# PSUM bank selection for the dense expert pass of the last batch element, interleaved with the sorted-expert loop

A Trainium2 kernel in raw Bass, reviewed for correctness before it was run.

## The reference

~~~python
import numpy as np
import jax
import jax.numpy as jnp
def _softmax(x, axis=-1):
    return jax.nn.softmax(x, axis=axis)
def _gelu(x):
    return jax.nn.gelu(x, approximate=True)
def _silu(x):
    return jax.nn.silu(x)
def _sigmoid(x):
    return jax.nn.sigmoid(x)
def _layernorm(x, axis=-1, eps=1e-05):
    m = jnp.mean(x, axis=axis, keepdims=True)
    v = jnp.var(x, axis=axis, keepdims=True)
    return (x - m) / jnp.sqrt(v + eps)
def _scatter_add(tgt, idx, src, axis=0):
    return tgt.at[idx].add(src)
def _segment_sum(src, seg, n):
    return jax.ops.segment_sum(src, seg, n)
kernel_name = 'mk_adaln_d1_jaxref_r8_597daf'
def setup_inputs(seed: int=0):
    np.random.seed(seed)
    _w = jnp.asarray
    def _L0_attn_setup():
        import jax, jax.numpy as jnp
        import numpy as np
        import math
        NUM_BUCKETS = 32
        MAX_DISTANCE = 128
        N_HEAD = 16
        HEAD_DIM = 64
        HIDDEN = 128
        def _rel_buckets(S):
            half = NUM_BUCKETS // 2
            max_exact = half // 2
            coeff = (half - max_exact) / math.log(MAX_DISTANCE / max_exact)
            pos = jnp.arange(S, dtype=jnp.int32)
            rel = pos[None, :] - pos[:, None]
            arel = jnp.abs(rel)
            base = jnp.where(rel > 0, half, 0)
            distant = max_exact + (jnp.log(jnp.maximum(arel, 1).astype(jnp.float32) / max_exact) * coeff).astype(jnp.int32)
            distant = jnp.minimum(distant, half - 1)
            return base + jnp.where(arel < max_exact, arel, distant)
        key = jax.random.key(seed)
        k1, k2, k3, k4 = jax.random.split(key, 4)
        B, S = (2, 256)
        std = 1.0 / math.sqrt(HIDDEN)
        x = jax.random.normal(k1, (B, S, HIDDEN), dtype=jnp.float32)
        emb_weight = jax.random.normal(k2, (NUM_BUCKETS, N_HEAD), dtype=jnp.float32) * 0.5
        qkv_w = jax.random.normal(k3, (3 * N_HEAD * HEAD_DIM, HIDDEN), dtype=jnp.float32) * std
        o_w = jax.random.normal(k4, (HIDDEN, N_HEAD * HEAD_DIM), dtype=jnp.float32) * std
        return {'x': x, 'emb_weight': emb_weight, 'qkv_w': qkv_w, 'o_w': o_w}
    _L0_attn_in = _L0_attn_setup()
    def _L0_ffn_setup():
        import jax, jax.numpy as jnp
        import numpy as np
        NUM_EXPERTS = 160
        TOP_K = 8
        ROUTED_SCALE = 2.5
        HIDDEN = 128
        INTER = 64
        key = jax.random.key(seed)
        ks = jax.random.split(key, 7)
        B, S = (1, 256)
        return {'hidden_states': jax.random.normal(ks[0], (B, S, HIDDEN), dtype=jnp.float32), 'router_w': jax.random.normal(ks[1], (NUM_EXPERTS, HIDDEN), dtype=jnp.float32) * 0.02, 'expert_bias': jnp.zeros((NUM_EXPERTS,), dtype=jnp.float32), 'w_gate': jax.random.normal(ks[2], (NUM_EXPERTS, INTER, HIDDEN), dtype=jnp.float32) * 0.02, 'w_down': jax.random.normal(ks[3], (NUM_EXPERTS, HIDDEN, INTER), dtype=jnp.float32) * 0.02, 'w_gate_shared': jax.random.normal(ks[4], (INTER, HIDDEN), dtype=jnp.float32) * 0.02, 'w_down_shared': jax.random.normal(ks[5], (HIDDEN, INTER), dtype=jnp.float32) * 0.02}
    _L0_ffn_in = _L0_ffn_setup()
    _L0_c = _w((lambda *s: np.random.randn(*s).astype(np.float32) * 0.05)(4, 128))
    _L0_wmod = _w((lambda *s: np.random.randn(*s).astype(np.float32) * 0.05)(128, 6 * 128) * 128 ** (-0.5))
    _d = {'L0_attn_x': _L0_attn_in['x'], 'L0_attn_emb_weight': _L0_attn_in['emb_weight'], 'L0_attn_qkv_w': _L0_attn_in['qkv_w'], 'L0_attn_o_w': _L0_attn_in['o_w'], 'L0_ffn_router_w': _L0_ffn_in['router_w'], 'L0_ffn_expert_bias': _L0_ffn_in['expert_bias'], 'L0_ffn_w_gate': _L0_ffn_in['w_gate'], 'L0_ffn_w_down': _L0_ffn_in['w_down'], 'L0_ffn_w_gate_shared': _L0_ffn_in['w_gate_shared'], 'L0_ffn_w_down_shared': _L0_ffn_in['w_down_shared'], 'L0_c': _L0_c, 'L0_wmod': _L0_wmod}
    _x0 = _d['L0_attn_x']
    _d['L0_attn_x'] = jax.random.normal(jax.random.fold_in(jax.random.key(seed), 1), (4, 512, 128), dtype=_x0.dtype)
    del _x0
    return _d
def reference(L0_attn_x, L0_attn_emb_weight, L0_attn_qkv_w, L0_attn_o_w, L0_ffn_router_w, L0_ffn_expert_bias, L0_ffn_w_gate, L0_ffn_w_down, L0_ffn_w_gate_shared, L0_ffn_w_down_shared, L0_c, L0_wmod):
    def _L0_attn_ref(x, emb_weight, qkv_w, o_w):
        import jax, jax.numpy as jnp
        import numpy as np
        import math
        NUM_BUCKETS = 32
        MAX_DISTANCE = 128
        N_HEAD = 16
        HEAD_DIM = 64
        HIDDEN = 128
        def _rel_buckets(S):
            half = NUM_BUCKETS // 2
            max_exact = half // 2
            coeff = (half - max_exact) / math.log(MAX_DISTANCE / max_exact)
            pos = jnp.arange(S, dtype=jnp.int32)
            rel = pos[None, :] - pos[:, None]
            arel = jnp.abs(rel)
            base = jnp.where(rel > 0, half, 0)
            distant = max_exact + (jnp.log(jnp.maximum(arel, 1).astype(jnp.float32) / max_exact) * coeff).astype(jnp.int32)
            distant = jnp.minimum(distant, half - 1)
            return base + jnp.where(arel < max_exact, arel, distant)
        B, S, D = x.shape
        qkv = x @ qkv_w.T
        qkv = qkv.reshape(B, S, 3, N_HEAD, HEAD_DIM)
        q = qkv[:, :, 0].transpose(0, 2, 1, 3)
        k = qkv[:, :, 1].transpose(0, 2, 1, 3)
        v = qkv[:, :, 2].transpose(0, 2, 1, 3)
        bias = emb_weight[_rel_buckets(S)]
        bias = bias.transpose(2, 0, 1)[None]
        scale = HEAD_DIM ** (-0.5)
        scores = jnp.einsum('bhqd,bhkd->bhqk', q, k) * scale + bias
        attn = jax.nn.softmax(scores, axis=-1)
        a = jnp.einsum('bhqk,bhkd->bhqd', attn, v)
        a = a.transpose(0, 2, 1, 3).reshape(B, S, N_HEAD * HEAD_DIM)
        return a @ o_w.T
    def _L0_ffn_ref(hidden_states, router_w, expert_bias, w_gate, w_down, w_gate_shared, w_down_shared):
        import jax, jax.numpy as jnp
        import numpy as np
        NUM_EXPERTS = 160
        TOP_K = 8
        ROUTED_SCALE = 2.5
        HIDDEN = 128
        INTER = 64
        B, S, H = hidden_states.shape
        x = hidden_states.reshape(-1, H)
        T = x.shape[0]
        logits = x @ router_w.T + expert_bias[None, :]
        probs = jax.nn.sigmoid(logits)
        top_w, top_idx = jax.lax.top_k(probs, TOP_K)
        top_w = top_w / (jnp.sum(top_w, axis=-1, keepdims=True) + 1e-09)
        top_w = top_w * ROUTED_SCALE
        combine = jnp.zeros((T, NUM_EXPERTS), dtype=x.dtype)
        combine = combine.at[jnp.arange(T)[:, None], top_idx].set(top_w)
        h1 = jax.nn.silu(jnp.einsum('th,eih->eti', x, w_gate))
        h1w = h1 * combine.T[:, :, None]
        routed = jnp.einsum('eti,ehi->th', h1w, w_down)
        shared = jax.nn.silu(x @ w_gate_shared.T) @ w_down_shared.T
        return (routed + shared).reshape(B, S, H)
    x = L0_attn_x
    mod = (_silu(L0_c) @ L0_wmod).reshape(L0_c.shape[0], 6, 1, -1)
    sa, ca, ga, sb, cb, gb = (mod[:, 0], mod[:, 1], mod[:, 2], mod[:, 3], mod[:, 4], mod[:, 5])
    ga = (2 * (ga >= 0) - 1) * jnp.maximum(jnp.abs(ga), 0.25)
    gb = (2 * (gb >= 0) - 1) * jnp.maximum(jnp.abs(gb), 0.25)
    h = _layernorm(x, axis=-1) * (1 + ca) + sa
    x = x + ga * _L0_attn_ref(h, L0_attn_emb_weight, L0_attn_qkv_w, L0_attn_o_w)
    h = _layernorm(x, axis=-1) * (1 + cb) + sb
    x = x + gb * _L0_ffn_ref(h, L0_ffn_router_w, L0_ffn_expert_bias, L0_ffn_w_gate, L0_ffn_w_down, L0_ffn_w_gate_shared, L0_ffn_w_down_shared)
    return x
_drawn_inputs = setup_inputs
def setup_inputs(seed=0):
    import zlib
    import numpy as np
    out = dict(_drawn_inputs(seed))
    spreads = {'L0_ffn_expert_bias': (0.0, 0.8)}
    factors = {'L0_attn_emb_weight': 2.717,
     'L0_ffn_router_w': 8.0,
     'L0_ffn_w_gate': 8.0,
     'L0_ffn_w_down': 8.0,
     'L0_ffn_w_gate_shared': 8.0,
     'L0_ffn_w_down_shared': 8.0}
    for name, (base, spread) in spreads.items():
        noise = np.random.default_rng([zlib.crc32(name.encode()), seed]).standard_normal(out[name].shape)
        drawn = base * np.exp(spread * noise) if base else spread * noise
        out[name] = jnp.asarray(drawn.astype(out[name].dtype))
    for name, factor in factors.items():
        out[name] = (out[name] * factor).astype(out[name].dtype)
    return out
~~~

## The kernel before

This version failed with a data race:

~~~text
PsumBankConflict: PSUM bank conflict (core 0): DVE READ(ps) and the earlier PE WRITE(ps) both use PSUM bank 2, partitions 0-31, and nothing orders them: the earlier instruction is PE instruction #2525 and engine DVE is only synchronized with PE instructions through #2518. Two engines may not access one 2048-byte PSUM bank within the same 32-partition quadrant at the same time, reads included and whether or not their bytes overlap (here partitions 0-63 on PE and 0-127 on DVE): the bank is one single-ported RAM per partition and the hardware does not arbitrate. On trn2 the NEFF runs to completion and NRT reports TRAINIUM_NC_ERROR_TYPE_PSUM_COLLISION (NRT_EXEC_COMPLETED_WITH_ERR, code 1004), a colliding read can return corrupted data and a colliding Activation or DVE write is mostly dropped; measured for every pairing of a PE write, an Activation read or write and a DVE read or write in one block, clean across quadrants and across banks. Order the two with a semaphore wait, or put them on different banks. (neuron-cc's scheduler fences such pairs, in a pass concourse does not run; Tile serializes the accesses to each PSUM bank.)
Prior Instruction I-6092 :  PE Matmult out=[dt.float32@ps_set+1408:[[4096, 64], [1, 128]]] in=[dt.float32@v_sb_set+768:[[2048, 128], [1, 128]], dt.float32@PT_set+384:[[8192, 128], [1, 64]]] start_tensor_calc=True stop_tensor_calc=True tile_size=(128, 64) tile_position=(0, 0) 
[cut]
~~~

Parts that the change does not touch are left out, as marked.

~~~python
import math
from contextlib import ExitStack
import numpy as np
import concourse.bass as bass
from concourse import mybir
from concourse.alu_op_type import AluOpType as ALU
F32 = mybir.dt.float32
F32R = mybir.dt.float32r
I32 = mybir.dt.int32
U32 = mybir.dt.uint32
ACT = mybir.ActivationFunctionType
AX = mybir.AxisListType
P = 128
B, S, D = 4, 512, 128
H, HD = 16, 64
NBUCKET, MAXDIST = 32, 128
E, I, TOPK = 160, 64, 8
ROUTED = 2.5
LN_EPS, SUM_EPS = 1e-5, 1e-9
T = B * S
QT = S // P
NT = T // P
HPAIRS = H // 2
UNITS = 2 * QT
STRIP = 2 * S - P
QKV = 3 * H * HD
HIGH, LOW = 0, 1
PASSES = ((HIGH, HIGH), (HIGH, LOW), (LOW, HIGH))
BANK_PROJ, BANK_S, BANK_T, BANK_O, BANK_Y = 0, 2, 4, 6, 7
BLOCK = 128
STEP = 8
# ... lines 32 to 37 left out
SORTED = 3
LAST = B - 1
TILES = QT * SORTED
GROUPS = ((0, 1), (2,))
EXTRA = tuple(-(-worst_extra(S * len(g)) // STEP) * STEP for g in GROUPS)
BLOCKS = tuple(E + extra for extra in EXTRA)
KNOWN_STEPS, CHOSEN_STEPS = E // STEP, sum(EXTRA) // STEP
GROUP_STEPS = tuple(blocks // STEP for blocks in BLOCKS)
NSTEPS = sum(GROUP_STEPS)
CHOSEN = (5, 8, 11, 14, 17, 20, 23, 26, 32, 38, 43, 48)
# ... lines 48 to 59 left out
STEPS = step_blocks()
NX, NCHOSEN, NY, NGATHER = 4, 4, 3, 2
LATE = (0, 1, 2, 3, 14, 15, 16, 17)
RANK_UNIT = 512
FILLS = {2: 1, 3: 1, 4: 0, 5: 0, 6: 1, 7: 2, 8: 1, 9: 1}
LAST_FILLS = {2: 1, 3: 1, 4: 1, 5: 2}
XT, GATE, DOWN = (0, 1), (2, 3), 4
SCATTERS = QT * TOPK
PAIRS = E // 2
ALONE = 2
BEHIND = NSTEPS - ALONE
COMBINED = (34, 36, 39, 42, 44, 47, 49, 51)
BETWEEN = (BEHIND + 11, BEHIND + 18, BEHIND + 25)
DENSE_BANKS, SUM_BANK = (6, 2, 3), 7
NROWS, NDENSE, DENSE_AHEAD = 4, 3, 2
MODULATE_BANK, LOGIT_BANKS, COMB_BANKS = 6, (7, 6), (6, 7)
SHARED_BANKS = (2, 3, 4)
BEFORE_BANKS, OWNER_BANK = (4, 5), 5
ON_POOL, ON_ACT, ON_DVE = 0, 1, 2
FIRST_SCATTER, SECOND_SCATTER = 2 * HPAIRS + 5, 3 * HPAIRS + 4
# ... lines 80 to 93 left out
NORMALISED = normalised_counts()
def adaln_block(nc, x, emb, qkv_t, o_t, router_t, expert_bias, gate_shared_t,
                down_shared_t, c_t, wmod, bucket_onehot, identity, route_table, block_iota, expert_rows, known_rows, zero_rows,
                out):
    G = HPAIRS * UNITS
    PAIR_STACKED = 4 * 16
    STACKED = PAIR_STACKED * HPAIRS // 2
    bias_rows = nc.dram_tensor("bias_rows", [H, 2 * S], F32, kind="Internal").ap()
    sorted_rows = tuple(nc.dram_tensor(f"sorted_rows{g}", [BLOCK * BLOCKS[g], D], F32, kind="Internal").ap()
                        for g in range(len(GROUPS)))
    late_rows = nc.dram_tensor("late_rows", [P, len(LATE) * 1024], F32, kind="Internal").ap()
    comb_rows = nc.dram_tensor("comb_rows", [E, S], F32, kind="Internal").ap()
    block_rows = tuple(rows.rearrange("(r w) d -> r w d", w=w) for rows, w in zip(sorted_rows, BLOCKS))
    ctx = ExitStack()
    with ctx:
        def sb(name, shape, dt=F32):
            return ctx.enter_context(nc.sbuf_tensor(name, shape, dt))
        def sem(name):
            return ctx.enter_context(nc.semaphore(name))
        ps = ctx.enter_context(nc.psum_tensor("ps", [P, 8, 512], F32))
# ... lines 114 to 120 left out
        PT = sb("PT", [P, 2, 2 * QT * S])
# ... lines 122 to 186 left out
        MASKS_AT = (1, 2, 3)
# ... lines 188 to 206 left out
        combT, combT2 = woT_flat[:, 0:S], woT_flat[0:E - P, S:2 * S]
        dense = tuple(strips[:, at:at + S] for at in (4608, 13312, 13824))
        spread = tuple(t.rearrange("p (k s) -> p k s", k=2) for t in (
            qk_flat[:, 0:1024], qk_flat[:, 1024:2048], k_low[:, :, :].rearrange("p l s -> p (l s)").bitcast(F32),
            hcur[:, :, :].rearrange("p l s -> p (l s)").bitcast(F32)))
# ... lines 212 to 249 left out
        s_comb, s_ctr, s_cev, s_cst = sem("combine"), sem("combine_transposed"), sem("combine_copied"), sem("combine_stored")
        s_spread = [sem(f"weights_spread{r}") for r in range(NROWS)]
        s_dgate, s_dsilu, s_dweigh, s_ddown = sem("dense_gated"), sem("dense_silu"), sem("dense_weighted"), sem("dense_down")
        s_dy, s_dytr, s_dfin = sem("dense_scaled"), sem("dense_transposed"), sem("dense_added")
# ... lines 254 to 265 left out
        QKV_STEPS = (0, 2, 4, 1, 3, 5)
        FIRST_ORDER = (0, 3, 1, 2)
        FIRST_BANKS = (BANK_S, BANK_O, BANK_Y, BANK_T + 1)
# ... lines 269 to 276 left out
        MODULATED, ROWS = 1, 2
# ... lines 278 to 282 left out
        def known(k):
            if k < 16:
                return s_known[k // 4], 64
            return (s_known[4], 32) if k < 18 else (s_known[k - 13], 16)
        def dense_bank(p):
            return DENSE_BANKS[0] if p < BEHIND else DENSE_BANKS[p % 3]
        def normalised(b, g):
            engine, count = NORMALISED[b * G + g]
# ... lines 291 to 294 left out
        def _(sp):
# ... lines 296 to 402 left out
            def load_spread(i):
                if i >= NROWS:
                    sp.wait_ge(s_dweigh, 2 * (i - NROWS) + 2)
                for half in range(2):
                    of = comb_rows[4 * i + half:4 * i + half + 1, :]
                    src = bass.AP(of.tensor, of.offset, [[0, I], [2 * S, 2], [1, S]])
                    sp.dma_start(spread[i % NROWS][half * I:(half + 1) * I, :, :], src).then_inc(s_spread[i % NROWS], 16)
            sp.wait_ge(s_ttr, B * G)
            sp.dma_start(iota, block_iota).then_inc(ld["iota"], 16)
# ... lines 412 to 432 left out
            spreads = iter(range(PAIRS // 2))
            for i in range(NROWS):
                load_spread(next(spreads))
            for s in range(NSTEPS):
# ... lines 437 to 460 left out
        def _(pe):
# ... lines 462 to 845 left out
            def dense_gate(p):
                k, j = divmod(p, STEP // 2)
                bank = dense_bank(p)
                pe.wait_ge(*known(k))
                if p < BEHIND:
# ... lines 851 to 859 left out
            def dense_down(p):
                k, j = divmod(p, STEP // 2)
                pe.wait_ge(s_dweigh, p + 1)
                nc.tensor.matmul(ps[:, SUM_BANK, :], known_weights[k][:, STEP * I + j * D:STEP * I + (j + 1) * D],
                                 dense[p % NDENSE], start=False, stop=p == PAIRS - 1,
                                 skip_group_check=True).then_inc(s_ddown, 1)
            transpose_blocks(0)
# ... lines 867 to 889 left out
        def _(act):
# ... lines 891 to 1019 left out
            def dense_silu(p):
                act.wait_ge(s_dgate, p + 1)
                inner = ps[:, dense_bank(p), :]
                nc.scalar.activation(inner, inner, ACT.Silu).then_inc(s_dsilu, 1)
            copy_probs(B - 1, HPAIRS - 1, 4)
# ... lines 1025 to 1137 left out
        def _(dve):
# ... lines 1139 to 1264 left out
                nc.vector.tensor_tensor(x_b, x_b, ps[:, BANK_Y, :], ALU.add).then_inc(s_x2, 1)
            def moments(b):
                dve.wait_ge(s_stats, b + 1)
                for n in range(QT * b, QT * (b + 1)):
                    last = nc.vector.bn_aggr(mv[:, n, :], stats[:, n, :])
                last.then_inc(s_aggr, 1)
            def variance_eps(b):
                tiles = slice(QT * b, QT * (b + 1))
                dve.wait_ge(s_aggr, b + 1)
                nc.vector.tensor_scalar_add(mv[:, tiles, 1], mv[:, tiles, 1], LN_EPS).then_inc(s_var2, 1)
            def norm2(b, tiles):
                dve.wait_ge(s_rstd2, b + 1)
                for t in tiles:
                    n = QT * b + t
                    last = nc.vector.tensor_scalar(rows[:, n, :], x_all[:, b, t * D:(t + 1) * D], mv[:, n, 0:1],
                                                   rstd[:, n:n + 1], ALU.subtract, ALU.mult)
                if tiles[-1] == QT - 1:
                    last.then_inc(xn_done, 1)
            def mark(ins):
                steps[0] += 1
                ins.then_inc(dve_step, 1)
            def settled():
                dve.wait_ge(dve_step, steps[0])
            def top(b, t):
                dve.wait_ge(s_sig, b + 1)
                mark(nc.vector.max(wts[:, QT * b + t, :], probs[b][:, t, :]))
            def index_top(b, t):
                settled()
                mark(nc.vector.max_index(topi[:, QT * b + t, :], wts[:, QT * b + t, :], probs[b][:, t, :]))
            def replace_top(b, t):
                settled()
                mark(nc.vector.match_replace(probs[b][:, t, :], wts[:, QT * b + t, :], probs[b][:, t, :], -1.0))
            def mask(b):
                settled()
                dve.wait_ge(ld["hcur"], 16 * min(b + 1, B - 1))
                nc.vector.tensor_scalar(masks[b], probs[b], 0.0, float(RANK_UNIT), ALU.is_lt, ALU.mult).then_inc(s_mask, 1)
            def sum_top(b):
                tiles = slice(QT * b, QT * (b + 1))
                settled()
                then(nc.vector.tensor_reduce(tsum[:, 0, tiles], wts[:, tiles, :], AX.X, ALU.add))
                mark(nc.vector.tensor_scalar_add(tsum[:, 0, tiles], tsum[:, 0, tiles], SUM_EPS))
            def scale_top(b):
                tiles = slice(QT * b, QT * (b + 1))
                settled()
                then(nc.vector.reciprocal(tsum[:, 1, tiles], tsum[:, 0, tiles]))
                mark(nc.vector.scalar_tensor_tensor(
                    out=wts[:, tiles, :], in0=wts[:, tiles, :], scalar=ROUTED,
                    in1=tsum[:, 1, tiles].rearrange("p (n o) -> p n o", o=1).broadcast_to([P, QT, TOPK]),
                    op0=ALU.mult, op1=ALU.mult))
            def count_blocks(b):
                counts = block_counts[b]
                dve.wait_ge(s_mask, b + 1)
                dve.wait_ge(s_for_dve, routed(b, COUNTED))
                ins = nc.vector.tensor_scalar(counts, ps[:, dve_bank[0], 0:2 * P], float(-RANK_UNIT), 0.0, ALU.add, ALU.max)
                ins.then_inc(s_by_dve, 1)
                dve.wait_ge(s_by_dve, routed(b, COUNTED))
                then(nc.vector.tensor_scalar(counts, counts, 16, None, ALU.arith_shift_right))
                to = fresh[b].rearrange("p h n -> p (h n)")
                if not first_of(b):
                    nc.vector.tensor_copy(to, counts).then_inc(s_fresh, 1)
                    return
                had = fresh[0].rearrange("p h n -> p (h n)").bitcast(F32)
                nc.vector.tensor_tensor(to, counts, had, ALU.subtract).then_inc(s_fresh, 1)
            def sum_masks(b):
                settled()
                then(nc.vector.tensor_tensor(masks[b][:, 0:2, :], masks[b][:, 0:2, :].bitcast(F32),
                                             masks[b][:, 2:4, :].bitcast(F32), ALU.add))
                nc.vector.tensor_tensor(masks[b][:, 0, :], masks[b][:, 0, :].bitcast(F32),
                                        masks[b][:, 1, :].bitcast(F32), ALU.add).then_inc(s_sums, 1)
            def set_bases(b):
                bank = dve_bank[0]
                dve.wait_ge(s_for_dve, routed(b, BASED))
                if not first_of(b):
                    nc.vector.tensor_copy(first_past[b], ps[:, bank, 0:E]).then_inc(s_by_dve, 1)
                    return
                had = ps[:, bank, E:2 * E]
                old, past, differs, threshold = (second[:, j, :] for j in range(4))
                dve.wait_ge(s_by_dve, routed(0, BASED))
                then(nc.vector.scalar_tensor_tensor(out=old, in0=had, scalar=0.0, in1=first_past[0], op0=ALU.is_gt,
                                                    op1=ALU.mult))
                row = base_row[32 * b:32 * b + 1, :]
                nc.vector.tensor_tensor(row, old[32 * b:32 * b + 1, :], row.bitcast(F32), ALU.add).then_inc(s_base1, 1)
                mark(nc.vector.tensor_copy(past, had))
                then(nc.vector.tensor_scalar(threshold, had, 1.0, float(BLOCK * RANK_UNIT), ALU.add, ALU.mult))
                ins = nc.vector.tensor_tensor(past, ps[:, bank, 0:E], past, ALU.subtract)
                ins.then_inc(s_by_dve, 1)
                dve.wait_ge(s_by_dve, routed(b, BASED))
                mark(nc.vector.tensor_tensor(differs, past, old, ALU.subtract))
            def add_expert_bias(b, half, bank):
                dve.wait_ge(s_logits, 2 * b + half + 1)
                if b == 0 and half == 0:
                    dve.wait_ge(ld["small"], 64)
                settled()
                nc.vector.tensor_tensor(
                    probs[b][:, 2 * half:2 * half + 2, :], ps[:, bank, 0:2 * E].rearrange("p (n e) -> p n e", e=E),
                    bias_all[:, :].rearrange("p (o e) -> p o e", o=1).broadcast_to([P, 2, E]), ALU.add).then_inc(s_added, 1)
            def place(b, half):
                ranked = ps[:, dve_bank[0], 0:2 * E].rearrange("p (n e) -> p n e", e=E)
                to = keys[b][:, 2 * half:2 * half + 2, :]
                def over(row):
                    return row.rearrange("p (o e) -> p o e", o=1).broadcast_to([P, 2, E])
                dve.wait_ge(s_for_dve, routed(b, RANKED0 + half))
                settled()
                if not first_of(b):
                    dve.wait_ge(s_by_dve, routed(b, BASED))
                    then(nc.vector.scalar_tensor_tensor(out=to, in0=ranked, scalar=float(BLOCK * RANK_UNIT),
                                                        in1=over(first_past[b]), op0=ALU.is_ge, op1=ALU.mult))
                else:
                    then(nc.vector.tensor_tensor(to, ranked, over(second[:, 3, :]), ALU.is_ge))
                    then(nc.vector.tensor_tensor(to, to, over(second[:, 2, :]), ALU.mult))
                nc.vector.tensor_tensor(to, to, ranked, ALU.add).then_inc(s_by_dve, 1)
            def keep_keys(b, half):
                to = keys[b][:, 2 * half:2 * half + 2, :]
                dve.wait_ge(s_by_dve, routed(b, RANKED0 + half))
                mark(nc.vector.scalar_tensor_tensor(out=to, in0=to, scalar=1.0 / RANK_UNIT,
                                                    in1=masks[b][:, 2 * half:2 * half + 2, :].bitcast(F32),
                                                    op0=ALU.mult, op1=ALU.mult))
            def top_keys(b, t):
                settled()
                mark(nc.vector.max(key8[:, QT * b + t, :], keys[b][:, t, :]))
            def decode(b):
                tiles, c = slice(QT * b, QT * (b + 1)), code[b]
                settled()
                flat = key8[:, tiles, :].rearrange("p n k -> p (n k)")
                then(nc.vector.tensor_scalar_add(c[:, 0, :], flat, -1.0))
                nc.vector.tensor_scalar(c[:, 1, :], c[:, 0, :], RANK_UNIT - 1, None, ALU.bitwise_and).then_inc(dve_step, 1)
                nc.vector.tensor_scalar(c[:, 2, :], c[:, 0, :], 16, None, ALU.arith_shift_right).then_inc(dve_step, 1)
                nc.vector.tensor_scalar(c[:, 3, :], c[:, 0, :], 9, BLOCK - 1, ALU.arith_shift_right,
                                        ALU.bitwise_and).then_inc(dve_step, 1)
                steps[0] += 3
            def destinations(b):
                tiles, c = slice(QT * b, QT * (b + 1)), code[b]
                settled()
                then(nc.vector.tensor_tensor(c[:, 1, :], c[:, 1, :], c[:, 2, :], ALU.add))
                nc.vector.scalar_tensor_tensor(
                    out=dest[:, tiles, :].rearrange("p n k -> p (n k)"), in0=c[:, 3, :],
                    scalar=float(BLOCKS[group_of(b)]), in1=c[:, 1, :], op0=ALU.mult, op1=ALU.add).then_inc(s_dest, 1)
            def index_keys(b, t):
                settled()
                nc.vector.max_index(found[b][:, t, :], key8[:, QT * b + t, :], keys[b][:, t, :]).then_inc(s_indexed, 1)
            def match_weights(b):
                tiles = slice(QT * b, QT * (b + 1))
                shape = [P, QT, TOPK, TOPK]
                settled()
                dve.wait_ge(s_indexed, QT * (b + 1))
                then(nc.vector.tensor_tensor(
                    same[b], found[b].rearrange("p n (j o) -> p n j o", o=1).broadcast_to(shape),
                    topi[:, tiles, :].rearrange("p n (o k) -> p n o k", o=1).broadcast_to(shape), ALU.is_equal))
                then(nc.vector.tensor_tensor(
                    same[b], same[b], wts[:, tiles, :].rearrange("p n (o k) -> p n o k", o=1).broadcast_to(shape), ALU.mult))
                nc.vector.tensor_reduce(wts[:, tiles, :], same[b], AX.X, ALU.add).then_inc(s_matched, 1)
            def compare_blocks():
                dve.wait_ge(s_cex, 1)
                dve.wait_ge(ld["iota"], 16)
                dve.wait_ge(s_v, B * HPAIRS)
                for bank, of in zip(BEFORE_BANKS, (slice(0, 2), slice(2, 3))):
                    to = inside[:, of, :, :].rearrange("p k h n -> p (k h) n")
                    many = 2 * (of.stop - of.start)
                    nc.vector.tensor_tensor(
                        to, ps[:, bank, 0:many * P].rearrange("p (k n) -> p k n", n=P),
                        iota.rearrange("p (o n) -> p o n", o=1).broadcast_to([P, many, P]), ALU.is_le).then_inc(s_ind, 1)
            def copy_owners():
                found_at = tuple(ps[0:1, OWNER_BANK, (2 + g) * P:(2 + g) * P + EXTRA[g]] for g in range(len(GROUPS)))
                dve.wait_ge(s_own, 1)
                settled()
                mark(nc.vector.tensor_scalar(owner_f[:, 0, 0:EXTRA[0]], found_at[0], E + 0.5, float(-E), ALU.is_gt, ALU.mult))
                then(nc.vector.tensor_scalar_add(owner_f[:, 2, 0:EXTRA[0]], found_at[0], -1.0))
                then(nc.vector.tensor_tensor(owner[:, 0:EXTRA[0]], owner_f[:, 0, 0:EXTRA[0]], owner_f[:, 2, 0:EXTRA[0]],
                                             ALU.add))
                nc.vector.tensor_scalar_add(owner[:, EXTRA[0]:sum(EXTRA)], found_at[1], -1.0).then_inc(s_owner, 1)
            def add_shared(b):
                dve.wait_ge(s_sd, b + 1)
                dve.wait_ge(s_mrowc, 1)
                if b >= 1:
                    dve.wait_ge(s_base, b)
                then(nc.vector.tensor_tensor(scaled.rearrange("p (t d) -> p t d", d=D),
                                             ps[:, SHARED_BANKS[2], :].rearrange("p (t d) -> p t d", d=D),
                                             gb_rows[:, b:b + 1, :].broadcast_to([P, QT, D]), ALU.mult))
                nc.vector.tensor_tensor(x_all[:, b, :], x_all[:, b, :], scaled, ALU.add).then_inc(s_base, 1)
            def combine_all_experts():
                for t in range(QT):
                    top(LAST, t)
                for t in range(QT):
                    settled()
                    mark(nc.vector.match_replace(comb[:, t, :], wts[:, QT * LAST + t, :], probs[LAST][:, t, :], 0.0))
                sum_top(LAST)
                tiles = slice(QT * LAST, NT)
                settled()
                mark(nc.vector.reciprocal(tsum[:, 1, tiles], tsum[:, 0, tiles]))
                then(nc.vector.tensor_tensor(comb, probs[LAST], comb, ALU.subtract))
                nc.vector.scalar_tensor_tensor(
                    out=comb, in0=comb, scalar=ROUTED,
                    in1=tsum[:, 1, tiles].rearrange("p (n o) -> p n o", o=1).broadcast_to([P, QT, E]),
                    op0=ALU.mult, op1=ALU.mult).then_inc(s_comb, 1)
            def weigh(p):
                i = p // 2
                dve.wait_ge(s_dsilu, p + 1)
                dve.wait_ge(s_spread[i % NROWS], 32 * (i // NROWS + 1))
                if p >= NDENSE:
                    dve.wait_ge(s_ddown, p - NDENSE + 1)
                nc.vector.tensor_tensor(dense[p % NDENSE], ps[:, DENSE_BANKS[p % 3], :], spread[i % NROWS][:, p % 2, :],
                                        ALU.mult).then_inc(s_dweigh, 1)
            def pair(b, n, final=False):
                now, before = b - 1, b - 2
                dve_bank[0] = BANK_PROJ + n % 2
                add_bias(b, n, 0)
                add_bias(b, n, 1)
                if n == 0:
                    first_low(1)
                    qk_low(b, 1)
                if n == 2 and b >= 1:
                    update_x(b - 1)
                    new_statistics(b - 1)
                if n >= 2:
                    copy_o(b, n - 2)
                if n >= 1:
                    copy_probs(b, n - 1, 5)
                invert_sums(b, n, 0)
                if now >= 0 and n == 7:
                    top(now, 2)
                    top(now, 3)
                    index_top(now, 0)
                elif now >= 0 and n == 8:
                    mask(now)
                if before >= 0 and n == 3:
                    top_keys(before, 0)
                elif before >= 0 and n == 4:
                    top_keys(before, 2)
                elif before >= 0 and n == 5:
                    index_keys(before, 1)
                add_bias(b, n, 2)
                add_bias(b, n, 3)
                if n == 0:
                    modulate(2)
                    modulate(3)
                if n >= 1:
                    copy_probs(b, n - 1, 7)
                invert_sums(b, n, 2)
                if before >= 0 and n in (2, 3):
                    place(before, n - 2)
                if now >= 0 and n == 2:
                    moments(now)
                elif now >= 0 and n == 3:
                    norm2(now, (0, 1))
                elif now >= 0 and n in (5, 6):
                    add_expert_bias(now, n - 5, dve_bank[0])
                elif now >= 0 and n == 7:
                    index_top(now, 1)
                    index_top(now, 2)
                    index_top(now, 3)
                elif now >= 0 and n == 8:
                    count_blocks(now)
                elif now >= 0 and n == 9:
                    set_bases(now)
                if before >= 0 and n == 4:
                    top_keys(before, 3)
                    decode(before)
                elif before >= 0 and n == 5:
                    index_keys(before, 2)
                    index_keys(before, 3)
                add_bias(b, n, 4)
                add_bias(b, n, 5)
                normalise(b, n, 2)
                if n == HPAIRS + 1:
                    gate_y(b)
                if n == 0:
                    qkv_low(3)
                    qkv_low(4)
                    qkv_low(5)
                copy_probs(b, n, 1)
                invert_sums(b, n, 4)
                if now >= 0 and n == 2:
                    variance_eps(now)
                elif now >= 0 and n == 3:
                    norm2(now, (2, 3))
                elif now >= 0 and n == 7:
                    for t in range(QT):
                        replace_top(now, t)
                elif now >= 0 and n == 8:
                    sum_top(now)
                if before >= 0 and n == 4:
                    destinations(before)
                elif before >= 0 and n == 5:
                    match_weights(before)
                elif before == 0 and n == 6:
                    sum_masks(before)
                add_bias(b, n, 6)
                add_bias(b, n, 7)
                if n == 0:
                    first_low(2)
                    first_low(3)
                copy_probs(b, n, 3)
                invert_sums(b, n, 6)
                if not (final and n >= HPAIRS - 2):
                    qk_low(b, n + 2)
                if now >= 0 and n == 6:
                    top(now, 0)
                    top(now, 1)
                elif now >= 0 and n == 9:
                    scale_top(now)
                if before >= 0 and n == 2:
                    keep_keys(before, 0)
                elif before >= 0 and n == 3:
                    keep_keys(before, 1)
                    top_keys(before, 1)
                elif before >= 0 and n == 4:
                    index_keys(before, 0)
            dve_bank = [0]
            qk_low(0, 0)
            then(statistics(3))
            add_eps(slice(QT, NT))
            invert_deviation(slice(QT, NT), 2)
            for b in range(1, B):
                norm(b, xn)
            modulate(1)
            pair(0, 0)
            pair(0, 1)
            sign_gates()
            for b in range(B - 1):
                for n in range(2, HPAIRS + 2):
                    pair(b, n)
            for n in range(2, HPAIRS):
                pair(B - 1, n, True)
            copy_o(B - 1, HPAIRS - 2)
            copy_probs(B - 1, HPAIRS - 1, 5)
            mask(2)
            copy_probs(B - 1, HPAIRS - 1, 7)
            dve_bank[0] = BANK_PROJ
            count_blocks(2)
            copy_o(B - 1, HPAIRS - 1)
            dve_bank[0] = BANK_PROJ + 1
            set_bases(2)
            gate_y(B - 1)
            dve_bank[0] = BANK_PROJ
            place(2, 0)
            update_x(B - 1)
            new_statistics(B - 1)
            moments(B - 1)
            variance_eps(B - 1)
            dve_bank[0] = BANK_PROJ + 1
            place(2, 1)
            norm2(B - 1, (0, 1, 2, 3))
            keep_keys(2, 0)
            keep_keys(2, 1)
            for t in range(QT):
                top_keys(2, t)
            decode(2)
            destinations(2)
            compare_blocks()
            copy_owners()
            for half in range(2):
                add_expert_bias(LAST, half, LOGIT_BANKS[half])
            combine_all_experts()
            for b in range(SORTED):
                add_shared(b)
            def copy_transposed(s):
                dve.wait_ge(s_xt, 2 * s + 2)
                nc.vector.tensor_copy(xT[:, s % 2, 512:1024], ps[:, XT[1], :]).then_inc(s_xd, 1)
            def copy_results(s):
                dve.wait_ge(s_down, s + 1)
                if s == 0:
                    dve.wait_ge(s_base, SORTED)
                elif s == 1:
                    dve.wait_ge(s_sd, B)
                elif s == 2:
                    dve.wait_ge(s_cst, 32)
                else:
                    dve.wait_ge(s_y[s % NY], 16 * (s // NY))
                nc.vector.tensor_copy(y_blocks[s % NY][:, 0:STEP:2, :],
                                      ps[:, DOWN, :].rearrange("p (j d) -> p j d", d=D)).then_inc(s_yd, 1)
            def combine(n):
                b, t = divmod(n, QT)
                got = picked[:, n % NGATHER, :, :]
                dve.wait_ge(s_pick[n % NGATHER], 16 * TOPK * (n // NGATHER + 1))
                then(nc.vector.tensor_tensor(product, got, wts[:, n, :].rearrange("p (k o) -> p k o", o=1).broadcast_to(
                    [P, TOPK, D]), ALU.mult))
                if n >= 2:
                    dve.wait_ge(s_fin, n - 1)
                then(nc.vector.tensor_reduce(acc[:, n % 2, :], product.rearrange("p k d -> p d k"), AX.X, ALU.add))
                then(nc.vector.tensor_tensor(acc[:, n % 2, :], acc[:, n % 2, :], gb_rows[:, b, :], ALU.mult))
                x_tile = x_all[:, b, t * D:(t + 1) * D]
                nc.vector.tensor_tensor(x_tile, x_tile, acc[:, n % 2, :], ALU.add).then_inc(s_fin, 1)
            def beside(s):
                if s == 0:
                    sum_top(2)
                    scale_top(2)
                    for t in range(QT):
                        index_keys(2, t)
                elif s == 1:
                    match_weights(2)
                elif s in COMBINED:
                    combine(COMBINED.index(s))
            copy_transposed(0)
            for s in range(NSTEPS):
                if s + 1 < NSTEPS:
                    copy_transposed(s + 1)
                if s >= 1:
                    copy_results(s - 1)
                if s >= ALONE:
                    weigh(s - ALONE)
                beside(s)
# ... lines 1666 to 1707 left out
_LAYOUT = {
# ... lines 1709 to 1719 left out
def kernel(**inputs):
# ... lines 1721 to 1727 left out
    given += [("bucket_onehot", bucket_table()), ("identity", np.eye(P, dtype=np.float32)),
              ("route_table", route_table()),
              ("block_iota", np.tile(np.arange(P, dtype=np.float32), (P, 1))),
# ... lines 1731 to 1733 left out
    for name, a in given:
        arrays[f"in_{name}"] = a
        args.append(nc.dram_tensor(f"in_{name}", a.shape, mybir.dt.from_np(a.dtype), kind="ExternalInput").ap())
    out = nc.dram_tensor("out_block", (B, S, D), F32, kind="ExternalOutput").ap()
# ... lines 1738 to 1741 left out
~~~

## The change

The last batch element runs through all 160 experts densely, two per pair, beside the sorted-expert steps of the other three batch elements. While those steps own PSUM banks 2 and 3 for their gates, every dense pair stays in bank 6; the remaining pairs rotate over banks 6, 2 and 3 once the loop is over. The weighting step on the Vector engine now takes its bank from `dense_bank(p)`, the same function the gate matmul and the Silu use, so all three stages of a pair address one bank.

~~~diff
--- before.py
+++ after.py
@@ -1461,9 +1461,9 @@
                 dve.wait_ge(s_dsilu, p + 1)
                 dve.wait_ge(s_spread[i % NROWS], 32 * (i // NROWS + 1))
                 if p >= NDENSE:
                     dve.wait_ge(s_ddown, p - NDENSE + 1)
-                nc.vector.tensor_tensor(dense[p % NDENSE], ps[:, DENSE_BANKS[p % 3], :], spread[i % NROWS][:, p % 2, :],
+                nc.vector.tensor_tensor(dense[p % NDENSE], ps[:, dense_bank(p), :], spread[i % NROWS][:, p % 2, :],
                                         ALU.mult).then_inc(s_dweigh, 1)
             def pair(b, n, final=False):
                 now, before = b - 1, b - 2
                 dve_bank[0] = BANK_PROJ + n % 2
~~~

## The check

The check is the build for the chip, then a run in the instruction-level simulator with its race detector on. The run must end, and the outputs must be finite and agree with the reference within bounds. The ways it can end:

A. it passes
B. a data race: two accesses to the same memory (SBUF, PSUM or DRAM) that nothing orders, a PSUM bank conflict among them
C. a semaphore race: a wait that different increments can meet, or an increment or clear that is not ordered with a wait and can change what the wait sees
D. deadlock or hang: instructions wait on each other for ever, whether the build finds the cycle, the simulator stops, or the run times out
E. NaN or inf turns up in an output or on the way
F. wrong values: finite, but they differ from the reference by more than the check allows
G. a read of memory that was never written or still holds another tile's data, or an access out of bounds
H. the build refuses the kernel: no space, an operand or instruction that the hardware rules do not allow, or a check of the builder such as low-precision accumulation
I. the chip stops the program with an error

## The review, before the run

**Cause of the reported conflict.** The earlier matmul writes `ps+1408`, which is bank 2, column 384, on partitions 0-63. Its operands have the shape of a sorted-step gate (128 by 64 stationary, 128 columns moving), and `GATE` is `(2, 3)`. The old `weigh(1)` read `DENSE_BANKS[1]`, bank 2, although the Silu of pair 1 had left its result in `ps[:, dense_bank(p), :]`, bank 6. So the old line both collided and read the wrong data. The PSUM page of the Trainium skill says different engines may not touch one bank and quadrant together, so a read needs ordering even when the bytes are disjoint.

**Range of the fix.** `EXTRA` is not shown in numbers. Twelve `CHOSEN` entries and a last `COMBINED` step of 51 point to 12 chosen steps, hence 40 + 12 = 52 steps and `BEHIND` = 50. In the loop, `weigh(s - ALONE)` covers p = 0..49, all below `BEHIND`, so every read is bank 6. From p = 50 on, `dense_bank(p)` equals the old expression. `dense_bank` is defined in the enclosing function, so the DVE block can call it.

**Bank 6 within the loop.** PE writes it, ACT rewrites it after `act.wait_ge(s_dgate, p + 1)`, and DVE reads it after `dve.wait_ge(s_dsilu, p + 1)`. The next gate must wait for `s_dweigh` to reach p; that wait sits in the part of `dense_gate` left out, under `if p < BEHIND:`. If the reported read is pair 1, as bank 2 suggests, gate 1 and Silu 1 had already reused bank 6 after `weigh(0)` without a report.

**Change of rotation.** Pairs 49, 50, 51, 52 use banks 6, 3, 6, 2. Gate 51 reuses bank 6 two pairs after 49, not three. A plain wait of `p - 2` = 49 would cover only `weigh(48)`; 50 is needed. It is safe if `dense_down(49)`, which waits for `s_dweigh` 50, precedes gate 51 on PE, or if the omitted branch waits explicitly. Gates 50 and 52 also need ACT to have finished with sorted gates 51 (bank 3) and 50 (bank 2); a sorted down-projection issued earlier on PE would give that. This place deserves the least trust, and the earlier run stopped long before it.

**`dense` buffers.** There are three, and `s_ddown >= p - 2` from p = 3 guards reuse exactly. The last slice ends at 13824 + 512 = 14336, equal to 16 strips of 896.

**`spread` buffers.** Each load raises its semaphore by 32. `32 * (i // NROWS + 1)` counts whole loads, and a reload waits for both earlier pairs through `2 * (i - NROWS) + 2`. Rows `4i + half + 2k` are experts `2p + half`, matching the stacked weights.

**Accumulation.** `dense_down` always uses `start=False` in bank 7. That is right if an earlier group opened the bank, presumably the shared expert of the last element; the opening matmul is not shown. The change does not affect it.

**Operand rules.** `weigh` takes one PSUM and one SBUF input, both from partition 0, fp32, 512 columns. One PSUM input respects the limit on the skill's PSUM page. The Silu in place in PSUM is a 4-byte write.

**Deadlock.** No wait or increment changed. DVE step s needs PE and ACT for pair s-2, and gate s-2 needs DVE step s-1, which makes no cycle. SP's reload of spread i needs `weigh(2i - 7)`, at step 2i-5, well before its use at 2i+2. SP's order inside the loop is not shown.

**Numerics.** The weighted values are now the Silu outputs of the same pair. `match_replace` followed by subtraction keeps only the top eight probabilities, as the reference does.

The visible fault is fully repaired and the three stages agree on every p. What remains is untested later code, mainly the hand-over at p = 50..52.

A 0.65, B 0.16, C 0.03, D 0.05, E 0.01, F 0.06, G 0.02, H 0.01, I 0.01

Forecast: A.

## The result

The version passed the check. It also gave the right result on a Trainium2 chip.

## Why

**What failed before.** The reported matmul writes `ps_set+1408`. With 512 columns to a bank, that is bank 2, column 384. `GATE` names banks 2 and 3 for the sorted steps, and the shape, 64 output partitions by 128 columns, fits a sorted gate. The old `weigh` read `DENSE_BANKS[p % 3]`, so pair 1, at s = 3, read bank 2. Among the DVE reads printed for that loop, only `weigh` could reach bank 2: `copy_transposed` reads `XT[1]`, bank 1, and `copy_results` reads `DOWN`, bank 4. The printed message cuts off the DVE instruction, so its tie to pair 1 is an inference. The one-expression change that follows and the pass that results support it strongly.

**Why no semaphore covered it.** `dve.wait_ge(s_dsilu, p + 1)` orders DVE after the dense gate and Silu of pair p. Those work in `dense_bank(p)`, bank 6. The wait says nothing about later sorted gates in bank 2, which matches the message: synchronized through #2518, conflict with #2525. Ordering alone would not have been enough either, because bank 2 did not hold pair 1's Silu output.

**Why the new index holds.** In the loop p = s - ALONE, with s at most NSTEPS - 1, so p is at most BEHIND - 1. Every `dense_bank(p)` there returns `DENSE_BANKS[0]`, bank 6. From p = BEHIND on, it returns the same bank as the old expression. Gate, Silu and weighting now name one bank for every pair. A slip such as `p <= BEHIND` in one of the three places alone would split pair 50 between banks 6 and 3, taking NSTEPS as 52 (40 known steps plus 12 `CHOSEN` entries). Not run.

**Bank 6 from pair to pair.** PE writes it, ACT rewrites it after `act.wait_ge(s_dgate, p + 1)`, and DVE reads it after the `s_dsilu` wait. What holds the next gate back until `weigh(p)` has read is left out. The clean race detector shows that an order exists; which line gives it stays open.

**The hand-over.** Pairs 49 to 52 use banks 6, 3, 6, 2. Gate 51 returns to bank 6 two pairs after 49, so it needs `s_dweigh` at 50. A wait sized for three-pair reuse would reach only 49 and, with nothing else ordering them, would let PE overwrite a bank that DVE may still read. The change leaves the waits here as they were but moves the read of `weigh(49)` from bank 2 to bank 6, and the passing run went through it cleanly. Whether a wait in the gate or PE's order behind `dense_down(49)` protects it is not settled.

**The `dense` buffers.** Pair p reuses the buffer of pair p - 3. `dve.wait_ge(s_ddown, p - NDENSE + 1)` asks for p - 2 down matmuls, which includes pair p - 3. Without the `+ 1` the wait would stop at pair p - 4, and, with nothing else ordering them, DVE could overwrite an operand that PE is reading. Not run.

**The `spread` buffers.** Each load has two DMAs of 16, and `32 * (i // NROWS + 1)` waits for whole loads. SP reloads only after `2 * (i - NROWS) + 2` weightings, which covers both pairs of the old contents. Each of the four buffers has its own semaphore, so increments for one buffer cannot satisfy a wait for another.

**Accumulation.** `dense_down` adds into bank 7 with `start=False` throughout. The right values show that the bank was opened properly; the code that opens it is left out.

## On a chip

On a chip, the `start=False` matmuls into bank 7 depend on the written-bits that earlier work left in physical PSUM unless an opening matmul clears that bank. This rests on the code and on the Trainium skill's page "PSUM — Partial Sum Buffer", which says the bits persist between kernels. Here the version also gave the right result on a Trainium2 chip.

## The review in hindsight

The forecast was right. The deciding step was "In the loop, `weigh(s - ALONE)` covers p = 0..49, all below `BEHIND`, so every read is bank 6", together with the remark that the new and old expressions agree from p = 50 on. It showed that the change repairs every in-loop read and alters nothing after the loop.

The count of 52 steps was not needed for that: s < NSTEPS gives s - ALONE < BEHIND whatever NSTEPS is. It was needed at the hand-over, to name pairs 49 to 52 and to work out their banks.

The review also saw that the old line read the wrong data as well as colliding, so a wait alone would not have repaired it. Most of the doubt went to the hand-over, with B at 0.16. The needed `s_dweigh` of 50 was worked out correctly, and the run showed the place to be ordered.

## What to carry to other kernels

When several engines work on one PSUM bank in turn and the bank changes with the phase of the loop, have every stage take it from one function, and compare the index expressions of writer, rewriter and reader over the whole range of the loop variable. A semaphore wait orders a reader after the stage that raised it and after what that stage was itself ordered behind; it does not by itself protect a read of a bank that another stage goes on writing. After a PSUM bank conflict, work out the bank from the printed offset and ask first whether the reader should be in that bank at all, before adding a wait.
